# A change to a kernel

A Trainium2 kernel in Tile for eight cores. Each change is traced through the code before it is run; then its result is given, and at the end why.

## The reference

~~~python
import numpy as np
import jax
import jax.numpy as jnp
def _softmax(x, axis=-1):
    return jax.nn.softmax(x, axis=axis)
def _gelu(x):
    return jax.nn.gelu(x, approximate=True)
def _silu(x):
    return jax.nn.silu(x)
def _sigmoid(x):
    return jax.nn.sigmoid(x)
def _layernorm(x, axis=-1, eps=1e-05):
    m = jnp.mean(x, axis=axis, keepdims=True)
    v = jnp.var(x, axis=axis, keepdims=True)
    return (x - m) / jnp.sqrt(v + eps)
def _scatter_add(tgt, idx, src, axis=0):
    return tgt.at[idx].add(src)
def _segment_sum(src, seg, n):
    return jax.ops.segment_sum(src, seg, n)
kernel_name = 'mk_macaron_d1_jaxref_r8_966a44'
def setup_float32(seed: int=0):
    np.random.seed(seed)
    _w = jnp.asarray
    def _L0_attn_setup():
        import jax, jax.numpy as jnp
        import numpy as np
        HIDDEN = 256
        KEY_DIM = 256
        NUM_HEADS = 16
        EPS = 1e-05
        def rms_norm(x, w, eps=EPS):
            ms = jnp.mean(x * x, axis=-1, keepdims=True)
            return x * jax.lax.rsqrt(ms + eps) * w
        key = jax.random.key(0)
        ks = jax.random.split(key, 6)
        bound = 1.0 / np.sqrt(HIDDEN)
        x = jax.random.normal(ks[0], (2, 256, HIDDEN), dtype=jnp.float32)
        rms_w = jnp.ones((HIDDEN,), dtype=jnp.float32)
        Wq = jax.random.uniform(ks[1], (HIDDEN, KEY_DIM), jnp.float32, -bound, bound)
        Wk = jax.random.uniform(ks[2], (HIDDEN, KEY_DIM), jnp.float32, -bound, bound)
        Wv = jax.random.uniform(ks[3], (HIDDEN, KEY_DIM), jnp.float32, -bound, bound)
        Wo = jax.random.uniform(ks[4], (KEY_DIM, HIDDEN), jnp.float32, -bound, bound)
        return {'x': x, 'rms_w': rms_w, 'Wq': Wq, 'Wk': Wk, 'Wv': Wv, 'Wo': Wo}
    _L0_attn_in = _L0_attn_setup()
    def _L0_ffn_setup():
        import jax, jax.numpy as jnp
        import numpy as np
        B, S, D, FF, E = (4, 256, 256, 1024, 2)
        key = jax.random.key(0)
        k0, k1, k2, k3, k4 = jax.random.split(key, 5)
        s = 0.02
        return {'hidden_states': jax.random.normal(k0, (B, S, D), jnp.float32), 'gate_w': jax.random.normal(k1, (E, D), jnp.float32) * s, 'w_gate': jax.random.normal(k2, (E, FF, D), jnp.float32) * s, 'w_up': jax.random.normal(k3, (E, FF, D), jnp.float32) * s, 'w_down': jax.random.normal(k4, (E, D, FF), jnp.float32) * s}
    _L0_ffn_in = _L0_ffn_setup()
    _d = {'L0_attn_x': _L0_attn_in['x'], 'L0_attn_rms_w': _L0_attn_in['rms_w'], 'L0_attn_Wq': _L0_attn_in['Wq'], 'L0_attn_Wk': _L0_attn_in['Wk'], 'L0_attn_Wv': _L0_attn_in['Wv'], 'L0_attn_Wo': _L0_attn_in['Wo'], 'L0_ffn_gate_w': _L0_ffn_in['gate_w'], 'L0_ffn_w_gate': _L0_ffn_in['w_gate'], 'L0_ffn_w_up': _L0_ffn_in['w_up'], 'L0_ffn_w_down': _L0_ffn_in['w_down']}
    _x0 = _d['L0_attn_x']
    _d['L0_attn_x'] = jax.random.normal(jax.random.fold_in(jax.random.key(0), 1), (8, 512, 256), dtype=_x0.dtype)
    del _x0
    return _d
def reference_float32(L0_attn_x, L0_attn_rms_w, L0_attn_Wq, L0_attn_Wk, L0_attn_Wv, L0_attn_Wo, L0_ffn_gate_w, L0_ffn_w_gate, L0_ffn_w_up, L0_ffn_w_down):
    def _L0_attn_ref(x, rms_w, Wq, Wk, Wv, Wo):
        import jax, jax.numpy as jnp
        import numpy as np
        HIDDEN = 256
        KEY_DIM = 256
        NUM_HEADS = 16
        EPS = 1e-05
        def rms_norm(x, w, eps=EPS):
            ms = jnp.mean(x * x, axis=-1, keepdims=True)
            return x * jax.lax.rsqrt(ms + eps) * w
        B, S, _ = x.shape
        residual = x
        xn = rms_norm(x, rms_w)
        q = (xn @ Wq).reshape(B, S, NUM_HEADS, KEY_DIM // NUM_HEADS)
        k = (xn @ Wk).reshape(B, S, NUM_HEADS, KEY_DIM // NUM_HEADS)
        v = (xn @ Wv).reshape(B, S, NUM_HEADS, KEY_DIM // NUM_HEADS)
        scale = 1.0 / jnp.sqrt(jnp.float32(KEY_DIM))
        scores = jnp.einsum('bshd,bthd->bhst', q, k) * scale
        causal = jnp.tril(jnp.ones((S, S), dtype=bool))
        scores = jnp.where(causal[None, None], scores, -jnp.inf)
        probs = jax.nn.softmax(scores, axis=-1)
        out = jnp.einsum('bhst,bthd->bshd', probs, v).reshape(B, S, KEY_DIM)
        return out @ Wo + residual
    def _L0_ffn_ref(hidden_states, gate_w, w_gate, w_up, w_down):
        import jax, jax.numpy as jnp
        import numpy as np
        B, S, D, FF, E = (4, 256, 256, 1024, 2)
        b, s, d = hidden_states.shape
        x = hidden_states.reshape(-1, d)
        logits = x @ gate_w.T
        probs = jax.nn.softmax(logits.astype(jnp.float32), axis=-1)
        sel = jnp.argmax(probs, axis=-1)
        top_w = jnp.take_along_axis(probs, sel[:, None], axis=-1)
        onehot = jax.nn.one_hot(sel, gate_w.shape[0], dtype=x.dtype)
        g = jnp.einsum('td,efd->etf', x, w_gate)
        u = jnp.einsum('td,efd->etf', x, w_up)
        h = jax.nn.silu(g) * u
        y = jnp.einsum('etf,edf->etd', h, w_down)
        out = jnp.einsum('etd,te->td', y, onehot * top_w)
        return out.reshape(b, s, d)
    x = L0_attn_x
    x = x + 0.5 * _L0_ffn_ref(_layernorm(x, axis=-1), L0_ffn_gate_w, L0_ffn_w_gate, L0_ffn_w_up, L0_ffn_w_down)
    x = x + _L0_attn_ref(_layernorm(x, axis=-1), L0_attn_rms_w, L0_attn_Wq, L0_attn_Wk, L0_attn_Wv, L0_attn_Wo)
    x = x + 0.5 * _L0_ffn_ref(_layernorm(x, axis=-1), L0_ffn_gate_w, L0_ffn_w_gate, L0_ffn_w_up, L0_ffn_w_down)
    return x
_drawn_inputs = setup_float32
def setup_float32(seed=0):
    import zlib
    import numpy as np
    out = dict(_drawn_inputs(seed))
    spreads = {'L0_attn_rms_w': (1.0, 0.6)}
    factors = {'L0_attn_Wq': 8.0,
     'L0_attn_Wk': 8.0,
     'L0_attn_Wv': 2.836,
     'L0_attn_Wo': 2.777,
     'L0_ffn_gate_w': 5.196,
     'L0_ffn_w_gate': 3.817,
     'L0_ffn_w_up': 3.774,
     'L0_ffn_w_down': 3.773}
    for name, (base, spread) in spreads.items():
        noise = np.random.default_rng([zlib.crc32(name.encode()), seed]).standard_normal(out[name].shape)
        drawn = base * np.exp(spread * noise) if base else spread * noise
        out[name] = jnp.asarray(drawn.astype(out[name].dtype))
    for name, factor in factors.items():
        out[name] = (out[name] * factor).astype(out[name].dtype)
    return out
def setup_inputs():
    return {k: jnp.asarray(v).astype(jnp.bfloat16) for k, v in setup_float32(0).items()}
def reference(**inputs):
    out = reference_float32(**{k: v.astype(jnp.float32) for k, v in inputs.items()})
    return jax.tree.map(lambda v: v.astype(jnp.bfloat16), out)
~~~

## The kernel

This version passes the check below.

~~~python
import numpy as np
import concourse.bass as bass
import concourse.tile as tile
from concourse import mybir
from contextlib import ExitStack
BF = mybir.dt.bfloat16
F32 = mybir.dt.float32
FH = mybir.dt.float16
ALU = mybir.AluOpType
ACTF = mybir.ActivationFunctionType
ET = mybir.EngineType
SHIFT = 26.0
def input_shard_spec():
    return {"L0_attn_x": (("core_a", "core_b", "hbm"), None, None)}
def kernel(tc, ins, outs):
    nc = tc.nc
    x_d = ins["L0_attn_x"]
    out = outs[0]
    with ExitStack() as st:
        P = st.enter_context(tc.sbuf_pool(name="persist", bufs=1))
        W = st.enter_context(tc.sbuf_pool(name="work", bufs=2))
        PF = st.enter_context(tc.psum_pool(name="pf", bufs=2))
        PSC = st.enter_context(tc.psum_pool(name="psc", bufs=2))
        PM = st.enter_context(tc.psum_pool(name="pm", bufs=1))
        def ptile(shape, dt, name):
            return P.tile(shape, dt, name=name, tag=name)
        x_bf = ptile([128, 4, 256], BF, "x_bf")
        x_src = x_d[0].rearrange("(i p) d -> p i d", p=128)
        gw = ptile([128, 2, 256], BF, "gw")
        wT = {}
        for kind in ("g", "u"):
            for e in range(2):
                wT[kind, e] = ptile([128, 2, 1024], BF, f"wT{kind}{e}")
        wdT = ptile([128, 8, 2, 256], BF, "wdT")
        nc.sync.dma_start(out=x_bf[:, 0:2], in_=x_src[:, 0:2])
        nc.scalar.dma_start(out=gw[:], in_=ins["L0_ffn_gate_w"][:, :].flatten().unsqueeze(0).broadcast_to([128, 512]).rearrange("p (e d) -> p e d", e=2))
        for e in range(2):
            nc.sync.dma_start_transpose(out=wT["g", e][:], in_=ins["L0_ffn_w_gate"][e])
        nc.sync.dma_start(out=x_bf[:, 2:4], in_=x_src[:, 2:4])
        for e in range(2):
            nc.sync.dma_start_transpose(out=wT["u", e][:], in_=ins["L0_ffn_w_up"][e])
        for e in range(2):
            nc.sync.dma_start_transpose(out=wdT[:, :, e, :], in_=ins["L0_ffn_w_down"][e])
        wraw = ptile([128, 3, 2, 256], BF, "wraw")
        wo = ptile([128, 2, 256], BF, "wo")
        for j, nm in enumerate(("L0_attn_Wq", "L0_attn_Wk", "L0_attn_Wv")):
            nc.sync.dma_start(out=wraw[:, j], in_=ins[nm][:, :].rearrange("(c p) n -> p c n", p=128))
        nc.sync.dma_start(out=wo[:], in_=ins["L0_attn_Wo"][:, :].rearrange("(c p) n -> p c n", p=128))
        rw_bf = ptile([128, 2], BF, "rw_bf")
        nc.scalar.dma_start(out=rw_bf[:], in_=ins["L0_attn_rms_w"][:].rearrange("(c p) -> p c", p=128))
        ident = ptile([128, 128], BF, "ident")
        identh = ptile([128, 128], FH, "identh")
        pm = ptile([128, 2], F32, "pm")
        gd = ptile([128, 256], F32, "gd")
        mhalf = ptile([128, 2], F32, "mhalf")
        nshift = ptile([128, 1], F32, "nshift")
        warm = ptile([128, 1], F32, "warm")
        rw = ptile([128, 2], F32, "rw")
        c1 = ptile([128, 2], F32, "c1")
        c8 = ptile([128, 2], F32, "c8")
        wqkv = ptile([128, 3, 2, 256], FH, "wqkv")
        x1 = ptile([128, 4, 256], F32, "x1")
        z = ptile([128, 4, 256], F32, "z")
        x2 = ptile([128, 4, 256], F32, "x2")
        kT = ptile([128, 2, 512], FH, "kT")
        qT = ptile([128, 2, 2, 512], FH, "qT")
        va = ptile([128, 4, 16, 17], BF, "va")
        xT2 = [ptile([128, 4, 128], FH, f"xT2{i}") for i in range(4)]
        s2 = [ptile([128, 2], F32, f"s2{i}") for i in range(4)]
        rin = ptile([128, 4, 2, 4, 2, 1], F32, "rin")
        ones = ptile([128, 1], F32, "ones")
        bad = ptile([1, 1], mybir.dt.int32, "bad")
        mine = [ptile([128, 256], BF, f"mine{i}") for i in range(3)]
        every = [ptile([128, 8, 256], BF, f"every{i}") for i in range(3)]
        mine3 = [ptile([128, 128], BF, f"mine3{j}") for j in range(2)]
        every3 = [ptile([128, 8, 128], BF, f"every3{j}") for j in range(2)]
        def ln_stats(src, n):
            st6 = W.tile([128, 6], F32, name="st6", tag="st6", bufs=4)
            nc.vector.bn_stats(st6[:], src)
            mv = W.tile([128, 2], F32, name="mv", tag="mv", bufs=8)
            nc.vector.bn_aggr(mv[:], st6[:])
            ve = W.tile([128, 2], F32, name="ve", tag="ve", bufs=4)
            if n == 2:
                nc.vector.tensor_scalar(out=ve[:, 1:2], in0=mv[:, 1:2], scalar1=1.0 + 1e-5, scalar2=1e-10, op0=ALU.mult, op1=ALU.add)
            nc.vector.tensor_scalar(out=ve[:, 0:1], in0=mv[:, 1:2], scalar1=1e-5, scalar2=None, op0=ALU.add)
            rstd = W.tile([128, 2], F32, name="rstd", tag="rstd", bufs=8)
            nc.gpsimd.tensor_tensor(out=rstd[:, 0:n], in0=ve[:, 0:n], in1=mhalf[:, 0:n], op=ALU.pow)
            return mv, rstd
        def logit(src, mean, dl):
            junk = W.tile([128, 256], F32, name="junk", tag="junk")
            nc.vector.scalar_tensor_tensor(out=junk[:], in0=src, scalar=mean, in1=gd[:],
                                           op0=ALU.subtract, op1=ALU.mult, accum_out=dl)
        def masked(src, mean, r):
            xm = W.tile([128, 2, 256], FH, name="xm", tag="xm")
            for e in range(2):
                nc.vector.tensor_scalar(out=xm[:, e], in0=src, scalar1=mean, scalar2=r[:, e:e + 1],
                                        op0=ALU.subtract, op1=ALU.mult)
            return xm
        def route_pair(i, after_stats=None):
            mv = W.tile([128, 2, 2], F32, name="mvp", tag="mvp")
            st6 = [W.tile([128, 6], F32, name="st6", tag="st6", bufs=4) for _ in range(2)]
            for j in range(2):
                nc.vector.bn_stats(st6[j][:], x_bf[:, i + j])
            for j in range(2):
                nc.vector.bn_aggr(mv[:, j], st6[j][:])
            ve = W.tile([128, 2], F32, name="ve", tag="ve", bufs=4)
            nc.vector.tensor_scalar(out=ve[:], in0=mv[:, :, 1], scalar1=1e-5, scalar2=None, op0=ALU.add)
            rstd = W.tile([128, 2], F32, name="rstd", tag="rstd", bufs=8)
            nc.gpsimd.tensor_tensor(out=rstd[:], in0=ve[:], in1=mhalf[:], op=ALU.pow)
            if after_stats:
                after_stats()
            dl = W.tile([128, 2], F32, name="dlp", tag="dlp")
            for j in range(2):
                logit(x_bf[:, i + j], mv[:, j, 0:1], dl[:, j:j + 1])
            r = W.tile([128, 2, 2], F32, name="rp", tag="rp")
            nc.vector.scalar_tensor_tensor(out=r[:, :, 0], in0=dl[:], scalar=0.0, in1=rstd[:], op0=ALU.is_ge, op1=ALU.mult)
            nc.vector.scalar_tensor_tensor(out=r[:, :, 1], in0=dl[:], scalar=0.0, in1=rstd[:], op0=ALU.is_lt, op1=ALU.mult)
            xms = [masked(x_bf[:, i + j], mv[:, j, 0:1], r[:, j]) for j in range(2)]
            return xms, [(dl[:, j:j + 1], rstd[:, j:j + 1], r[:, j]) for j in range(2)]
        def route_a(src):
            mv, rs = ln_stats(src, 1)
            rstd = rs[:, 0:1]
            dl = W.tile([128, 1], F32, name="dl", tag="dl", bufs=4)
            logit(src, mv[:, 0:1], dl[:])
            r = W.tile([128, 2], F32, name="r01", tag="r01", bufs=4)
            nc.vector.tensor_scalar(out=r[:, 0:1], in0=dl[:], scalar1=0.0, scalar2=rstd, op0=ALU.is_ge, op1=ALU.mult)
            nc.vector.tensor_scalar(out=r[:, 1:2], in0=dl[:], scalar1=0.0, scalar2=rstd, op0=ALU.is_lt, op1=ALU.mult)
            return masked(src, mv[:, 0:1], r), (dl[:], rstd, r[:])
        def route_w(dl, rstd, r, s=None):
            th = W.tile([128, 1], F32, name="thr", tag="thr", bufs=4)
            nc.scalar.activation(th[:], dl, ACTF.Tanh, scale=rstd)
            q = W.tile([128, 2], F32, name="q01", tag="q01", bufs=4)
            nc.vector.scalar_tensor_tensor(out=q[:], in0=r, scalar=0.0, in1=c8[:], op0=ALU.is_gt, op1=ALU.mult)
            if s is None:
                s = W.tile([128, 2], F32, name="s01", tag="s01", bufs=4)
            nc.vector.scalar_tensor_tensor(out=s[:], in0=c1[:], scalar=th[:], in1=q[:], op0=ALU.add, op1=ALU.mult)
            return s
        def route_b(xm, on_act=True, tag="mb", xT=None):
            ps = PM.tile([128, 4, 128], FH, name="xtp", tag=tag)
            for b in range(4):
                nc.tensor.transpose(ps[:, b], xm[:].rearrange("p e d -> p (e d)")[:, b * 128:(b + 1) * 128], identh[:])
            if xT is None:
                xT = W.tile([128, 4, 128], FH, name="xT", tag="xT", bufs=4)
            (nc.scalar.copy if on_act else nc.vector.tensor_copy)(xT[:], ps[:])
            return xT
        def gu(kind, half, xT, ps):
            for c in range(4):
                for b in range(4):
                    nc.tensor.matmul(ps[:, c], lhsT=wT[kind, b // 2][:, b % 2, (4 * half + c) * 128:(4 * half + c + 1) * 128], rhs=xT[:, b], start=(b == 0), stop=(b == 3))
        def bank(tag):
            return (PF if tag == "f" else PM).tile([128, 4, 128], F32, name="gu", tag=tag)[:]
        def silu(S, ps, t1):
            n = ps.shape[1]
            th = W.tile([128, n, 128], F32, name=f"th{n}", tag=f"th{n}")
            with tc.high_priority(offset=9000):
                nc.scalar.activation(th[:], ps, ACTF.Tanh, scale=0.5)
                nc.vector.scalar_tensor_tensor(out=t1, in0=th[:], scalar=1.0, in1=ps, op0=ALU.add, op1=ALU.mult)
        def f_g(S, half, tag="f"):
            if half == 0:
                S["t1"] = W.tile([128, 8, 128], F32, name="t1", tag="t1", bufs=4)
            ps = bank(tag)
            gu("g", half, S["xT"], ps)
            silu(S, ps, S["t1"][:, 4 * half:4 * half + 4])
        def f_g2(S):
            S["t1"] = W.tile([128, 8, 128], F32, name="t1", tag="t1", bufs=4)
            ps = PSC.tile([128, 8, 128], F32, name="g2", tag="s")
            for half in range(2):
                gu("g", half, S["xT"], ps[:, 4 * half:4 * half + 4])
            silu(S, ps[:], S["t1"][:])
        def f_u(S, half, tag="f"):
            ps = bank(tag)
            gu("u", half, S["xT"], ps)
            if half == 0:
                S["hT"] = W.tile([128, 8, 128], BF, name="hT", tag="hT")
            with tc.high_priority(offset=9000):
              nc.vector.tensor_tensor(out=S["hT"][:, 4 * half:4 * half + 4], in0=S["t1"][:, 4 * half:4 * half + 4], in1=ps, op=ALU.mult)
        def f_d(S, half):
            if half == 0:
                S["po"] = PF.tile([128, 2, 256], F32, name="po", tag="f")
            po = S["po"]
            for c in range(4 * half, 4 * half + 4):
                nc.tensor.matmul(po[:].rearrange("p e d -> p (e d)"), lhsT=S["hT"][:, c],
                                 rhs=wdT[:, c].rearrange("p e d -> p (e d)"), start=(c == 0), stop=(c == 7))
            if half == 1:
                s = S["s"]
                t2 = W.tile([128, 256], F32, name="t2", tag="t2")
                nc.vector.scalar_tensor_tensor(out=t2[:], in0=po[:, 0], scalar=s[:, 0:1], in1=S["resid"], op0=ALU.mult, op1=ALU.add)
                nc.vector.scalar_tensor_tensor(out=S["dst"], in0=po[:, 1], scalar=s[:, 1:2], in1=t2[:], op0=ALU.mult, op1=ALU.add)
                S["done"] = True
        def f_last(S, col):
            cs = slice(col * 128, col * 128 + 128)
            po = PF.tile([128, 2, 128], F32, name="pl", tag="f")
            for c in range(8):
                nc.tensor.matmul(po[:], lhsT=S["hT"][:, c], rhs=wdT[:, c, :, cs], start=(c == 0), stop=(c == 7))
            s = S["s"]
            t2 = W.tile([128, 128], F32, name="t2l", tag="t2l")
            nc.vector.scalar_tensor_tensor(out=t2[:], in0=po[:, 0], scalar=s[:, 0:1], in1=S["resid"][:, cs], op0=ALU.mult, op1=ALU.add)
            nc.vector.scalar_tensor_tensor(out=S["dst"][col], in0=po[:, 1], scalar=s[:, 1:2], in1=t2[:], op0=ALU.mult, op1=ALU.add)
            send(3 + col, mine3[col], every3[col])
            if col == 1:
                for j in range(2):
                    nc.sync.dma_start(out=out[:, 384:512, j * 128:(j + 1) * 128].rearrange("r p d -> p r d"), in_=every3[j][:])
        def pieces(S):
            if S is F2[3]:
                return [(f_g, S, 0), (f_g, S, 1), (f_u, S, 0, "ma"), (f_u, S, 1, "mb"), (f_last, S, 0), (f_last, S, 1)]
            return [(f_g, S, 0), (f_g, S, 1), (f_u, S, 0), (f_u, S, 1), (f_d, S, 0), (f_d, S, 1)]
        GRP = (4, 2, 1, 1)
        groups = [(g, par) for g in range(2) for par in range(2)]
        def scores(i, u, pair, probs, mT=None):
            t = slice(i * 128, i * 128 + 128)
            n = (i + 1) * 128
            G = GRP[i]
            gs = groups[u * G:(u + 1) * G]
            sc = PSC.tile([128, 2, 512], F32, name="sc", tag="s")
            for j, (g, par) in enumerate(gs):
                for kt in range(i + 1):
                    for hh in range(2):
                        row = 64 * pair + 32 * hh
                        c0 = j * n + kt * 128
                        nc.tensor.matmul(sc[:, hh, c0:c0 + 128], lhsT=kT[row:row + 32, g, kt * 128:(kt + 1) * 128],
                                         rhs=qT[row:row + 32, par, g, t], start=True, stop=mT is None)
                        if mT is not None:
                            nc.tensor.matmul(sc[:, hh, c0:c0 + 128], lhsT=mT[1][:, g * 8 + (2 * pair + hh) * 2 + par], rhs=mT[0][:], start=False, stop=True)
            pt = W.tile([128, 2, G, n], BF, name=f"pT{i}", tag=f"pT{i}", bufs=(2, 4, 8, 8)[i])
            nc.scalar.activation(pt[:].rearrange("p h g n -> p h (g n)"), sc[:, :, 0:G * n], ACTF.Exp,
                                 bias=nshift[:] if mT is None else 0.0, scale=0.0625)
            nc.gpsimd.affine_select(out=pt[:, :, :, i * 128:], in_=pt[:, :, :, i * 128:], pattern=[[0, 2], [0, G], [1, 128]],
                                    compare_op=ALU.is_ge, fill=0.0, base=0, channel_multiplier=-1)
            for j, (g, par) in enumerate(gs):
                for hh in range(2):
                    probs[g, 2 * pair + hh, par] = pt[:, hh, j]
        def pv(i, g, probs, on):
            po = PM.tile([128, 4, 2, 17], F32, name="pvo", tag="mb")
            for hh in range(4):
                for par in range(2):
                    for kt in range(i + 1):
                        nc.tensor.matmul(po[:, hh, par], lhsT=probs[g, hh, par][:, kt * 128:(kt + 1) * 128], rhs=va[:, kt, g * 8 + hh * 2 + par], start=(kt == 0), stop=(kt == i))
            nc.vector.reciprocal(rin[:, i, g], po[:, :, :, 16:17])
            nc.vector.tensor_tensor(out=on[:, g], in0=po[:, :, :, 0:16], in1=rin[:, i, g].broadcast_to([128, 4, 2, 16]), op=ALU.mult)
        def new_on():
            return W.tile([128, 2, 4, 2, 16], FH, name="on", tag="on")
        def att_T(on):
            ps = PM.tile([128, 2, 128], FH, name="otp", tag="mb")
            for dc in range(2):
                nc.tensor.transpose(ps[:, dc], on[:, dc].rearrange("p a b d -> p (a b d)"), identh[:])
            oT = W.tile([128, 2, 128], FH, name="oT", tag="oT")
            nc.scalar.copy(oT[:], ps[:])
            return oT
        def att_out(i, oT):
            pw = PM.tile([128, 256], F32, name="pw", tag="mb")
            for dc in range(2):
                nc.tensor.matmul(pw[:], lhsT=oT[:, dc], rhs=wo[:, dc], start=(dc == 0), stop=(dc == 1))
            nc.vector.tensor_tensor(out=x2[:, i], in0=pw[:], in1=z[:, i], op=ALU.add)
            xm, rw_ = route_a(x2[:, i])
            route_w(*rw_, s2[i])
            return xm
        def check():
            c = W.tile([128, 64], F32, name="chk", tag="chk")
            r = rin[:].rearrange("p i g a b o -> p (i g a b o)")
            nc.vector.tensor_scalar(out=c[:], in0=r, scalar1=1e-30, scalar2=None, op0=ALU.is_ge)
            cnt = W.tile([128, 1], F32, name="cnt", tag="cnt")
            c2 = W.tile([128, 64], F32, name="chk2", tag="chk2")
            nc.vector.scalar_tensor_tensor(out=c2[:], in0=r, scalar=1e30, in1=c[:], op0=ALU.is_le, op1=ALU.mult, accum_out=cnt[:])
            ps = PM.tile([1, 1], F32, name="chkp", tag="ma")
            nc.tensor.matmul(ps[:], lhsT=cnt[:], rhs=ones[:], start=True, stop=True)
            nc.vector.tensor_scalar(out=bad[:], in0=ps[:], scalar1=8191.5, scalar2=None, op0=ALU.is_lt)
        def exact():
            cmask = W.tile([128, 128], F32, name="cmask", tag="cmask", bufs=1)
            nc.gpsimd.memset(cmask[:], 0.0)
            nc.gpsimd.affine_select(out=cmask[:], in_=cmask[:], pattern=[[-1, 128]], compare_op=ALU.is_ge, fill=-1e30, base=0, channel_multiplier=1)
            sel = W.tile([16, 16, 128], BF, name="sel", tag="sel", bufs=1)
            nc.gpsimd.memset(sel[:], -1.0)
            nc.gpsimd.affine_select(out=sel[:], in_=sel[:], pattern=[[-1, 16], [0, 128]], compare_op=ALU.is_equal, fill=0.0, base=0, channel_multiplier=1)
            for i in range(4):
                t = slice(i * 128, i * 128 + 128)
                n = (i + 1) * 128
                mx = W.tile([128, 16], F32, name="mx", tag="mx")
                for g in range(2):
                    for par in range(2):
                        for hh in range(4):
                            row, h = 32 * hh, g * 8 + hh * 2 + par
                            ps = PSC.tile([128, 2, 512], F32, name="sq", tag="s")
                            nc.tensor.matmul(ps[:, 0, 0:n], lhsT=qT[row:row + 32, par, g, t], rhs=kT[row:row + 32, g, 0:n], start=True, stop=True)
                            sm = W.tile([128, 512], F32, name="sm", tag="sm")
                            nc.vector.tensor_tensor(out=sm[:, i * 128:n], in0=ps[:, 0, i * 128:n], in1=cmask[:], op=ALU.add)
                            if i:
                                nc.vector.tensor_copy(sm[:, 0:i * 128], ps[:, 0, 0:i * 128])
                            nc.vector.tensor_reduce(out=mx[:, h:h + 1], in_=sm[:, 0:n], axis=mybir.AxisListType.X, op=ALU.max)
                mb = W.tile([128, 16], BF, name="mxb", tag="mxb")
                nc.vector.tensor_copy(mb[:], mx[:])
                ps = PM.tile([16, 128], BF, name="mtp", tag="ma")
                nc.tensor.transpose(ps[:], mb[:], ident[:])
                mT = W.tile([16, 128], BF, name="mT", tag="mT")
                nc.vector.tensor_copy(mT[:], ps[:])
                probs, on = {}, new_on()
                for u in range(4 // GRP[i]):
                    for pair in range(2):
                        scores(i, u, pair, probs, (mT, sel))
                for g in range(2):
                    pv(i, g, probs, on)
                xm = att_out(i, att_T(on))
                route_b(xm, xT=xT2[i])
                if i < 3:
                    for p in pieces(F2[i]):
                        do(p)
        def chain(i):
            t = slice(i * 128, i * 128 + 128)
            mv, rs = ln_stats(x1[:, i], 2)
            rx = W.tile([128, 256], FH, name="rx", tag="rx")
            nc.vector.tensor_scalar(out=rx[:], in0=x1[:, i], scalar1=mv[:, 0:1], scalar2=rs[:, 1:2], op0=ALU.subtract, op1=ALU.mult)
            nm = W.tile([128, 2], F32, name="nm", tag="nm", bufs=4)
            nc.vector.tensor_scalar(out=nm[:, 0:1], in0=mv[:, 0:1], scalar1=rs[:, 0:1], scalar2=-1.0, op0=ALU.mult, op1=ALU.mult)
            nc.vector.tensor_scalar(out=nm[:, 1:2], in0=rs[:, 0:1], scalar1=1.0, scalar2=None, op0=ALU.add)
            yield 0, 3.6
            ps = PM.tile([128, 2, 128], FH, name="rtp", tag="ma")
            for dc in range(2):
                nc.tensor.transpose(ps[:, dc], rx[:, dc * 128:(dc + 1) * 128], identh[:])
            rT = W.tile([128, 2, 128], FH, name="rT", tag="rT")
            nc.scalar.copy(rT[:], ps[:])
            yield 0.15, 0.8
            ps = PM.tile([128, 2, 2, 128], F32, name="qk", tag="ma")
            for j in range(2):
                for g in range(2):
                    for dc in range(2):
                        nc.tensor.matmul(ps[:, j, g], lhsT=wqkv[:, j, dc, g * 128:(g + 1) * 128], rhs=rT[:, dc], start=(dc == 0), stop=(dc == 1))
            nc.vector.tensor_copy(kT[:, :, t], ps[:, 1])
            for par in range(2):
                nc.scalar.activation(qT[:, par, :, t], ps[:, 0], ACTF.Copy, scale=pm[:, par:par + 1])
            ps = PM.tile([128, 256], F32, name="vv", tag="ma")
            for dc in range(2):
                nc.tensor.matmul(ps[:], lhsT=rT[:, dc], rhs=wqkv[:, 2, dc], start=(dc == 0), stop=(dc == 1))
            nc.scalar.copy(va[:, i, :, 0:16], ps[:].rearrange("p (h d) -> p h d", d=16))
            yield 0.8, 1.4
            while turn[0] != i:
                yield 0, 0.1
            probs, on = {}, new_on()
            G = GRP[i]
            for u in range(4 // G):
                for pair in range(2):
                    scores(i, u, pair, probs)
                    if not (i == 0 and pair == 0):
                        yield 0.2 + 0.08 * G * (i + 1), 0.25 * G * (i + 1)
            turn[0] += 1
            nc.gpsimd.tensor_scalar(out=z[:, i], in0=x1[:, i], scalar1=nm[:, 1:2], scalar2=nm[:, 0:1], op0=ALU.mult, op1=ALU.add)
            pv(i, 0, probs, on)
            yield 0.22 * (i + 1), 0.5
            pv(i, 1, probs, on)
            yield 0.22 * (i + 1), 0.8
            oT = att_T(on)
            yield 0.15, 0.7
            xm = att_out(i, oT)
            if i == 3:
                check()
            yield 0.27, 4.0
            S = F2[i]
            S["xT"], S["s"] = route_b(xm, xT=xT2[i]), s2[i]
            S["t"] = clk[0] + 0.27 + 0.6
            yield 0.27, 0
        turn = [0]
        clk = [0.0]
        cc = [None]
        def open_cc():
            allb = every + every3
            for e in allb:
                nc.gpsimd.tensor_copy(e[:, 0, 0:1], x2[:, 0, 0:1])
            cc[0] = late.enter_context(tc.collective(replica_groups=[list(range(8))], shared_outs=[e[:] for e in allb], sems=5))
        def send(n, src, dst):
            c = cc[0]
            inc = c.remote_dma_broadcast_einops(dst[:], src[:], remote_sem=c.sems[n], repeat="R p f -> S p R f")
            c.wait_inc(c.sems[n], inc, acquire=[dst[:]])
        F1 = [dict(resid=x_bf[:, i], dst=x1[:, i]) for i in range(4)]
        F2 = [dict(resid=x2[:, i], dst=mine[i][:]) for i in range(3)]
        F2.append(dict(resid=x2[:, 3], dst=[m[:] for m in mine3]))
        def do(p):
            p[0](*p[1:])
        with tc.manual_schedule(engines={ET.PE, ET.DVE, ET.Activation, ET.Pool}):
            nc.gpsimd.memset(ident[:], 1.0)
            nc.gpsimd.affine_select(out=ident[:], in_=ident[:], pattern=[[1, 128]], compare_op=ALU.is_equal, fill=0.0, base=0, channel_multiplier=-1)
            nc.vector.memset(mhalf[:], -0.5)
            nc.vector.memset(ones[:], 1.0)
            nc.vector.memset(nshift[:], -SHIFT)
            for c, v in ((c1, 1.0), (c8, 0.125)):
                nc.vector.memset(c[:, 0:1], v)
                nc.vector.memset(c[:, 1:2], -v)
            nc.scalar.activation(warm[:], nshift[:], ACTF.Tanh)
            nc.vector.tensor_copy(identh[:], ident[:])
            nc.vector.tensor_reduce(out=pm[:, 1:2], in_=ident[:].rearrange("p (a b c) -> p a b c", b=2, c=16)[:, :, 1, :], axis=mybir.AxisListType.XY, op=ALU.add)
            nc.vector.tensor_scalar(out=pm[:, 0:1], in0=pm[:, 1:2], scalar1=-1.0, scalar2=1.0, op0=ALU.mult, op1=ALU.add)
            for _ in range(5):
                wp = PM.tile([128, 8, 128], BF, name="wp", tag="mb")
                for c in range(8):
                    nc.tensor.transpose(wp[:, c], ident[:], ident[:])
            def gdiff():
                nc.vector.tensor_tensor(out=gd[:], in0=gw[:, 0], in1=gw[:, 1], op=ALU.subtract)
                nc.vector.tensor_scalar(out=gd[:], in0=gd[:], scalar1=0.5, scalar2=None, op0=ALU.mult)
            def wp(n):
                for _ in range(n):
                    t = PM.tile([128, 8, 128], BF, name="wp", tag="mb")
                    for c in range(8):
                        nc.tensor.transpose(t[:, c], ident[:], ident[:])
            xms, late_w = route_pair(0, gdiff)
            for j in range(2):
                F1[j]["xT"] = route_b(xms[j], j == 1, ("ma", "mb")[j])
            wp(1)
            xms, lw = route_pair(2)
            late_w += lw
            f_g(F1[0], 0)
            f_g(F1[0], 1)
            f_g2(F1[1])
            for j in range(2):
                F1[2 + j]["xT"] = route_b(xms[j], j == 1, ("ma", "mb")[j])
            f_u(F1[0], 0)
            f_u(F1[0], 1)
            for i in range(4):
                F1[i]["s"] = route_w(*late_w[i])
            nc.gpsimd.memset(va[:, :, :, 16:17], 1.0)
            nc.gpsimd.tensor_copy(rw[:], rw_bf[:])
            f_g2(F1[2])
            for dc in range(2):
                nc.scalar.activation(wqkv[:, :, dc], wraw[:, :, dc], ACTF.Copy, scale=rw[:, dc:dc + 1])
        with ExitStack() as late:
            p1 = [pieces(S) for S in F1]
            filler = p1[0][4:] + p1[1][2:] + p1[3][:2] + p1[2][2:] + p1[3][2:]
            for S in F1:
                S["t"] = 0.0
            for S in F2[:3]:
                filler += pieces(S)
            live = []
            nxt = 0
            fi = 0
            while fi < len(filler) or live:
                ready = [c for c in live if c[1] <= clk[0]]
                if ready:
                    c = ready[0]
                    try:
                        with tc.high_priority(offset=5000 - 1000 * c[2]):
                            cost, lat = next(c[0])
                        clk[0] += cost
                        c[1] = clk[0] + lat
                    except StopIteration:
                        live.remove(c)
                    continue
                if fi < len(filler) and filler[fi][1].get("t", 1e9) <= clk[0]:
                    do(filler[fi])
                    fi += 1
                    clk[0] += 1.08
                    if nxt < 4 and F1[nxt].get("done"):
                        live.append([chain(nxt), clk[0] + 1.0, nxt])
                        nxt += 1
                    continue
                clk[0] += 0.05
            flag = nc.values_load(bad[0:1, 0:1], min_val=0, max_val=1)
            with tc.If(flag != 0, preferred_fallthrough_block=False, name="exact"):
                exact()
            open_cc()
            for i in range(3):
                send(i, mine[i], every[i])
                nc.sync.dma_start(out=out[:, i * 128:(i + 1) * 128, :].rearrange("r p d -> p r d"), in_=every[i][:])
            for p in pieces(F2[3]):
                do(p)
~~~

## The check

Each version is built for the chip and then run in the instruction-level simulator with its race detector on. The run must end, and the outputs must be finite and agree with the reference within bounds. A version can fail by a data race, a semaphore race, a deadlock, NaN or inf, wrong values, a read of memory that it has not written, or a refusal by the build. The simulator fills memory that was never written with NaN and refuses most reads of bytes that still belong to an earlier tile. Tile gives a tile its slot at its first write; tiles of one tag take their slots in the order in which the code first writes them, while other ready work may be reordered; a deadlock over slots is found when the kernel is built.

## Change 1, to the kernel above

~~~diff
--- before.py
+++ after.py
@@ -9,7 +9,7 @@
 ALU = mybir.AluOpType
 ACTF = mybir.ActivationFunctionType
 ET = mybir.EngineType
-SHIFT = 26.0
+SHIFT = 200.0
 def input_shard_spec():
     return {"L0_attn_x": (("core_a", "core_b", "hbm"), None, None)}
 def kernel(tc, ins, outs):
~~~

### Trace

1. The diff has one hunk: `SHIFT = 26.0` becomes `SHIFT = 200.0`. The only use is `nc.vector.memset(nshift[:], -SHIFT)`, an F32 `[128, 1]` tile. No shape, tag, PSUM bank, semaphore or index changes.

2. Readers of `nshift`. The first is `nc.scalar.activation(warm[:], nshift[:], ACTF.Tanh)`; tanh(-200) is -1, and `warm` is read nowhere. The second is `bias=nshift[:] if mT is None else 0.0` in `scores`. Both follow the same memset under the same name, so the ordering is that of the old constant. No race or space question arises.

3. What does the main softmax now compute? The Trainium skill's ScalarE page states func(scale * in + bias), so `pt` = exp(0.0625*qk - 200). It also gives -Inf to 0 for exp and calls it near 0 far negative. In fp32, exp(-88) is about 6e-39 and exp(-104) is below the smallest subnormal. A nonzero value therefore needs a scaled score above about 96.

4. How large are the scaled scores? The input of Wq is layernormed, then multiplied by `rms_w` drawn as exp(0.6 n), whose mean square is about 2.05. Wq entries are uniform within 1/16 times 8, variance 1/12. Each q element then has variance near 256*2.05/12 = 44, and k likewise. The dot product over 16 dims has a deviation near 4*44 = 175, times 0.0625 about 11. Typical scores lie within tens of zero; 96 is nearly nine deviations.

5. First trip: tile i = 0, query row 0 has one legal key after `affine_select`. Its score for a head is some number with deviation near 11, so its exponent is near -200 and `pt` is 0. Row 127 with 128 keys has a maximum near 30, exponent -170, again 0. Last tile i = 3, row 511: a maximum near 40 gives -160, again 0. Essentially all 16 heads and 512 rows give zero everywhere.

6. Under 26 the same row 0 gave about exp(-26), and a score of -40 gave exp(-66), near 2e-29; both are positive normals. This agrees with the passing version and with the 1e30 bound in `check`.

7. `pv`: the matmul uses `va[..., 16]` = 1.0, so `po[:, :, :, 16:17]` is the row sum, now 0. `nc.vector.reciprocal(rin[:, i, g], po[:, :, :, 16:17])` takes 1/0 and writes inf into `rin`. The product `po[..., 0:16] * rin` is 0 * inf = NaN in `on`. No clamp stands between.

8. Where does the NaN travel? `att_T` transposes `on`, `att_out` puts NaN into `x2[:, i]`, and `route_a` and `route_w` feed it to bn_stats, pow and Tanh. `masked` and `route_b` fill `xT2[i]`, and the F2 pieces write NaN to `mine[i]` for i = 0 to 2.

9. Does the fallback repair the outputs? `check` counts `r >= 1e-30` and `r <= 1e30`; inf fails the second, `cnt` falls below 64, the sum is below 8191.5 and `bad` becomes 1. `tc.If(flag != 0` then runs `exact()`. It recomputes the maxima, subtracts them through `sel`, uses bias 0.0, and rewrites `x2`, `s2`, `xT2` and `mine[0..2]`. `open_cc` and `send` follow. The final outputs could therefore be finite and right.

10. Does the fallback hold other hazards? In `scores` with `mT`, the product at rows `64 * pair + 32 * hh` and the K = 16 product at partition 0 write one bank, from different row tiles when row is not 0. The Trainium skill's PSUM page says writes from different row tiles into one bank collide unless synchronised; no wait beyond queue order is printed. This becomes reachable because `exact()` now runs, but only after step 7. `pT` counts fit: 2, 4, 8, 8 tiles per i against the same bufs.

11. Weighing. The inf at `reciprocal` is met first, on every schedule, in tile 0, long before the branch. The branch is meant to discard it, so outputs may end finite, which is the remaining route to a pass; the row-tile hazard weakens that route. The check's failure list includes NaN or inf, and the intermediates certainly hold both. The forecast is a failure by non-finite values on the way.

Verdict before the run: it produces NaN or inf (chance of passing: 27 in 100).

### Result

The version produced NaN or inf.

~~~text
concourse.bass_interp.WorkerFailure: Worker process crashed during simulation: 1 (exit code 1), 2 (exit code 1), 3 (exit code 1), 4 (exit code 1), 5 (exit code 1), 6 (exit code 1), 7 (exit code 1), 8 (exit code 1)
Worker 1 raised bass_rust.NonfiniteError: rin_158 has 16384 nonfinite elements, 100%
(The other workers' errors are in this exception's `raised`, and on stderr.)
~~~

## Trying a fix

Step 7 found it: `rin_158` holds inf because `reciprocal` divides by row sums that `SHIFT = 200.0` drives to 0. The 16384 elements are likely 128*4*2*16, the broadcast read in `pv`. The sum needs a floor whose reciprocal is finite yet above `check`'s 1e30.

~~~diff
--- before.py
+++ after.py
@@ -236,5 +236,6 @@
                     for kt in range(i + 1):
                         nc.tensor.matmul(po[:, hh, par], lhsT=probs[g, hh, par][:, kt * 128:(kt + 1) * 128], rhs=va[:, kt, g * 8 + hh * 2 + par], start=(kt == 0), stop=(kt == i))
-            nc.vector.reciprocal(rin[:, i, g], po[:, :, :, 16:17])
+            nc.vector.tensor_scalar(out=rin[:, i, g], in0=po[:, :, :, 16:17], scalar1=1e-35, scalar2=None, op0=ALU.max)
+            nc.vector.reciprocal(rin[:, i, g], rin[:, i, g])
             nc.vector.tensor_tensor(out=on[:, g], in0=po[:, :, :, 0:16], in1=rin[:, i, g].broadcast_to([128, 4, 2, 16]), op=ALU.mult)
         def new_on():
~~~

A zero sum now gives 1e35, which is finite, and 0 * 1e35 leaves `on` at 0. `check` still rejects it, so `exact()` runs and rewrites the results. No tile or bank is added. The new risk is that `exact()` runs at all: its exponent of masked scores could overflow before `affine_select`, and its products mix row tiles within a bank. Neither seems likely to stop the check. Chance of passing: 72 in 100.

The patched version failed with a data race.

~~~text
concourse.bass_interp.WorkerRaceCondition: Worker process crashed during simulation: 1 (exit code 1), 2 (exit code 1), 3 (exit code 1), 4 (exit code 1), 5 (exit code 1), 6 (exit code 1), 7 (exit code 1), 8 (exit code 1)
Worker 1 raised bass_rust.PsumBankConflict: PSUM bank conflict (core 0): PE WRITE(sc_1826) and the earlier PE WRITE(sc_1826) both use PSUM bank 3, partitions 0-31, and nothing orders them: the earlier instruction is PE instruction #1979 and engine PE is only synchronized with PE instructions through #1975. PSUM collision: two Tensor Engine matmuls from different row tiles (stationary operands at SBUF partitions 32 and 0, tiling mode 32x128) write the same PSUM bank quadrant (partitions 0-127 and 0-127) without ordering. The PE array runs different row tiles of one tiling mode concurrently; on  [cut]
[cut]
~~~

### A second try, on top of the first

The first fault is gone: no inf is reported, and the branch now runs, where a hidden fault shows. Both writes in the message go to `sc_1826`, bank 3, with stationary operands at partitions 32 and 0. In `scores` at pair 0 and hh 1, `row` is 32 for `lhsT=kT[row:row+32, ...]`, while the maximum's product reads `mT[1][:, ...]`, a 16-row operand at partition 0. Both write `sc[:, hh, c0:c0 + 128]`, and the array may run two row tiles at once. Pair 1 repeats the slip with rows 64 and 96. Each bank of `sc` needs one row tile, or a wait or an explicit drain between its row tiles. A separate PSUM tile would lose the accumulation, so the maxima and selector are repeated at partitions 0, 32, 64 and 96, each with 16 zero rows, and the second product reads `row:row + 32` too.

~~~diff
--- before.py
+++ after.py
@@ -221,6 +221,8 @@
                                          rhs=qT[row:row + 32, par, g, t], start=True, stop=mT is None)
                         if mT is not None:
-                            nc.tensor.matmul(sc[:, hh, c0:c0 + 128], lhsT=mT[1][:, g * 8 + (2 * pair + hh) * 2 + par], rhs=mT[0][:], start=False, stop=True)
+                            nc.tensor.matmul(sc[:, hh, c0:c0 + 128], lhsT=mT[1][row:row + 32, g * 8 + (2 * pair + hh) * 2 + par], rhs=mT[0][row:row + 32, :], start=False, stop=True)
             pt = W.tile([128, 2, G, n], BF, name=f"pT{i}", tag=f"pT{i}", bufs=(2, 4, 8, 8)[i])
+            if mT is not None:
+                nc.vector.tensor_scalar(out=sc[:, :, 0:G * n], in0=sc[:, :, 0:G * n], scalar1=1000.0, scalar2=None, op0=ALU.min)
             nc.scalar.activation(pt[:].rearrange("p h g n -> p h (g n)"), sc[:, :, 0:G * n], ACTF.Exp,
                                  bias=nshift[:] if mT is None else 0.0, scale=0.0625)
@@ -270,7 +272,11 @@
             nc.gpsimd.memset(cmask[:], 0.0)
             nc.gpsimd.affine_select(out=cmask[:], in_=cmask[:], pattern=[[-1, 128]], compare_op=ALU.is_ge, fill=-1e30, base=0, channel_multiplier=1)
-            sel = W.tile([16, 16, 128], BF, name="sel", tag="sel", bufs=1)
-            nc.gpsimd.memset(sel[:], -1.0)
-            nc.gpsimd.affine_select(out=sel[:], in_=sel[:], pattern=[[-1, 16], [0, 128]], compare_op=ALU.is_equal, fill=0.0, base=0, channel_multiplier=1)
+            sel4 = W.tile([128, 16, 4], F32, name="sel4", tag="sel4", bufs=1)
+            nc.gpsimd.memset(sel4[:], -1.0)
+            nc.gpsimd.affine_select(out=sel4[:], in_=sel4[:], pattern=[[-1, 16], [-32, 4]], compare_op=ALU.is_equal, fill=0.0, base=0, channel_multiplier=1)
+            sel1 = W.tile([128, 16, 1], F32, name="sel1", tag="sel1", bufs=1)
+            nc.vector.tensor_reduce(out=sel1[:, :, 0], in_=sel4[:], axis=mybir.AxisListType.X, op=ALU.add)
+            sel = W.tile([128, 16, 128], BF, name="sel", tag="sel", bufs=1)
+            nc.vector.tensor_copy(sel[:], sel1[:].broadcast_to([128, 16, 128]))
             for i in range(4):
                 t = slice(i * 128, i * 128 + 128)
@@ -288,9 +294,11 @@
                                 nc.vector.tensor_copy(sm[:, 0:i * 128], ps[:, 0, 0:i * 128])
                             nc.vector.tensor_reduce(out=mx[:, h:h + 1], in_=sm[:, 0:n], axis=mybir.AxisListType.X, op=ALU.max)
-                mb = W.tile([128, 16], BF, name="mxb", tag="mxb")
-                nc.vector.tensor_copy(mb[:], mx[:])
-                ps = PM.tile([16, 128], BF, name="mtp", tag="ma")
-                nc.tensor.transpose(ps[:], mb[:], ident[:])
-                mT = W.tile([16, 128], BF, name="mT", tag="mT")
+                mb = W.tile([128, 4, 32], BF, name="mxb", tag="mxb")
+                nc.vector.memset(mb[:], 0.0)
+                for b in range(4):
+                    nc.vector.tensor_copy(mb[:, b, 0:16], mx[:])
+                ps = PM.tile([128, 128], BF, name="mtp", tag="ma")
+                nc.tensor.transpose(ps[:], mb[:].rearrange("p r c -> p (r c)"), ident[:])
+                mT = W.tile([128, 128], BF, name="mT", tag="mT")
                 nc.vector.tensor_copy(mT[:], ps[:])
                 probs, on = {}, new_on()
~~~

Both products of a bank now use the same 32 partitions, so queue order suffices. The sum is unchanged, since the added rows are zero. The cap of 1000 lies above every legal difference and keeps exp of a masked score at or below exp(62.5), closing a possible inf before `affine_select`. Extra SBUF is under 1 KiB per partition. Risks are an access form the build refuses and untested later parts of the branch; both look small. Chance of passing: 77 in 100.

The patched version passed the check.

The patches keep `SHIFT = 200.0`. The floor only quiets the objection to an inf that the fallback would discard; the repeated maxima and selector remove the row-tile collision itself. The first forecast's "Neither seems likely to stop the check" was false for the row tiles: they stopped it. The pass confirms the fallback's order and values, but on no chip. It gives up the main softmax: its zero sums send these inputs through `exact()`. The cap of 1000 was not tested alone, so its need is unproven.

## Why change 1 failed

The first rule is arithmetic from the code: a constant shift must leave each row's sum large enough that the reciprocal which `pv` takes of it is finite in fp32. At 26.0 the sums were positive normals, and that protected the division. The objection to nonfinite values is the simulator's.

The second rule is the Trainium skill's PSUM page: two TensorE writes from different row tiles of one tiling mode into one bank and quadrant need an order, and queue order does not give it. In `exact()` the product with `kT[row:row + 32]` and the one with the 16-row selector broke it wherever `row` was not 0. The flag test had protected those lines, since at 26.0 the branch was not needed.

`check` was written for the first case: inf fails `op0=ALU.is_le` against 1e30, `bad` becomes 1, and `exact()` recomputes the results before any `send`. On a chip this inf would be discarded by that branch, so over the inf only the checker objects; the row-tile collision inside the branch is a hazard of the chip itself.

The trace in hindsight. The forecast was right. Step 7 decided it, and steps 4 and 5 supplied the sizes: 256*2.05/12 is about 44, 4*44/16 is 11, and 96 is nearly nine deviations. The failing run left the doubt of step 9 open, since it ended before the fallback; the patched version shows that the fallback can give finite and right outputs. Step 10 named the second hazard correctly, and the first try ran into it once the branch was reached.

To carry over. When a softmax uses a constant shift instead of the row maximum, compare the shift with each row's largest scaled score plus about 88, since beyond that the reciprocal of the row's sum can overflow in fp32, and beyond about 104 the exponentials are zero. Then follow such a row sum into the reciprocal: a guarded fallback further on does not stop the simulator from objecting to the inf. A change that makes a rarely taken fallback run also exposes the faults inside it, so trace its matmuls by row tile and bank too.
